# A change to a kernel

A Trainium2 kernel in raw Bass. Each change is traced through the code before it is run; then its result is given, and at the end why.

## The inputs

The reference program's inputs, by name, type and shape:

~~~text
x: float32 [16, 64, 512]
ctx_4096: float32 [16, 64, 512]
pos_BxS2: int32 [16, 64]
mask_BxSxS2_ik0: int32 [16, 64, 64]
L0_xattn_Wq: float32 [64, 64]
L0_xattn_bq: float32 [64]
L0_xattn_Wk: float32 [64, 64]
L0_xattn_bk: float32 [64]
L0_xattn_Wv: float32 [64, 64]
L0_xattn_bv: float32 [64]
L0_xattn_Wo: float32 [64, 64]
L0_xattn_bo: float32 [64]
L0_ffn_gate_w: float32 [512, 8]
L0_ffn_expert_w: float32 [8, 512, 512]
L1_ffn_gate_w: float32 [512, 8]
L1_ffn_up_w: float32 [512, 1024]
L1_ffn_down_w: float32 [1024, 512]
L1_ffn_fc1_w: float32 [512, 256]
L1_ffn_fc2_w: float32 [256, 512]
L1_ffn_expert_w: float32 [256, 256]
L1_ffn_ln_gamma: float32 [512]
L1_ffn_ln_beta: float32 [512]
L2_xattn_Wq: float32 [512, 4096]
L2_xattn_Wk: float32 [512, 1024]
L2_xattn_Wv: float32 [512, 1024]
L2_xattn_Wo: float32 [4096, 512]
L2_ffn_weight: float32 [512, 512]
L2_ffn_bias: float32 [512]
L2_ffn_centroids: float32 [64, 512]
L2_ffn_assignments: int32 [512]
L3_xattn_Wq: float32 [512, 512]
L3_xattn_bq: float32 [512]
L3_xattn_Wk: float32 [512, 512]
L3_xattn_bk: float32 [512]
L3_xattn_Wv: float32 [512, 512]
L3_xattn_bv: float32 [512]
L3_xattn_interference: float32 [16, 4, 4]
L3_xattn_amp: float32 [1]
L3_xattn_Wo: float32 [512, 512]
L3_xattn_bo: float32 [512]
L3_ffn_c1_w: float32 [16, 512]
L3_ffn_c2_w: float32 [1792, 16]
L3_ffn_w1: float32 [1792, 512]
L3_ffn_w2t: float32 [1792, 512]
~~~

## The kernel

This version passes the check below. Parts that the changes do not touch are left out, as marked.

~~~python
from contextlib import ExitStack
import numpy as np
import concourse.bass as bass
from concourse import mybir
F32 = mybir.dt.float32
F32R = mybir.dt.float32r
I32 = mybir.dt.int32
U32 = mybir.dt.uint32
ALU = mybir.AluOpType
ACT = mybir.ActivationFunctionType
AX = mybir.AxisListType.X
P = 128
B, S, D = 16, 64, 512
# ... lines 14 to 16 left out
HALF = N // 2
EPS = 1e-5
NEG = -1e9
H0, WIN = 8, 16
HD0 = S // H0
PADL = WIN // 2
KW = D + WIN - 1
# ... lines 24 to 52 left out
    at, cols = {}, 0
    for name, a in parts.items():
        at[name] = (cols, cols + a.shape[1])
# ... lines 56 to 109 left out
X, XT, CT, C, CONST = 0, 4096, 8192, 12288, 16384
CONST_AT = constants()[1]
NCONST = (max(b for _, b in CONST_AT.values()) + 7) // 8 * 8
SMALL = CONST + NCONST
R = (SMALL + 1024 + 7) // 8 * 8
WORDS = 53200
STAT, MEAN, RSTD, HALVES, NBIAS, W0 = SMALL, SMALL + 48, SMALL + 64, SMALL + 72, SMALL + 80, SMALL + 96
# ... lines 117 to 121 left out
    def __init__(self, sem, base=0, total=None):
        self.sem, self.base, self.total = sem, base, total
# ... lines 124 to 126 left out
class Machine:
    def __init__(self, nc, ctx, dram, out):
        self.nc, self.ctx, self.dram, self.out = nc, ctx, dram, out
        self.at = (nc.sbuf_base + 31) // 32 * 32
        self.A = self.buf("arena", 0, R)
        self.plain, self.split, self.words = None, None, 0
        self.bank = ctx.enter_context(nc.psum_tensor("banks", [P, 8, 512], F32))
# ... lines 134 to 138 left out
    def sem(self, name, total=None):
        if self.fresh:
            self.fresh -= 1
            s = Sem(self.ctx.enter_context(self.nc.semaphore(name)), 0, total)
        else:
            old = self.spare.pop(0)
            s = Sem(old.sem, old.base + old.total, total)
        if total:
            self.spare.append(s)
        return s
    def buf(self, name, at, words, dtype=F32):
        assert at + words <= WORDS and at % 8 == 0
        return self.nc.alloc_sbuf_tensor_at(name, [P, words], dtype, offset=self.at + 4 * at)
    def use(self, name, words, split=0):
        self.words = words
        self.plain = self.buf(name, R, words)
        self.split = self.buf(name + "_split", R + words, split, F32R) if split else None
    def f(self, at, n, *shape):
        if at < R:
            t = self.A[:, at:at + n]
        elif at < R + self.words:
            t = self.plain[:, at - R:at - R + n]
        else:
            return self.r(at, n, *shape).bitcast(F32)
        return shaped(t, shape)
    def r(self, at, n, *shape):
        at -= R + self.words
        assert at >= 0
        return shaped(self.split[:, at:at + n], shape)
    def const(self, name):
        lo, hi = CONST_AT[name]
        return self.A[:, CONST + lo:CONST + hi]
    def load(self, sp, to, src, sem, part=P):
        sp.dma_start(self.f(to, src.shape[-1])[0:part, :], src).then_inc(sem.sem, 16)
    def own(self, v, ins):
        ins.then_inc(self.vector_self.sem, 1)
        self.vector_own += 1
        v.wait_ge(*self.vector_self(self.vector_own))
    def moments(self, v, norm, t):
        f = self.f
        self.own(v, v.bn_stats(f(STAT + 6 * t, 6), f(X + t * D, D)))
        ins = v.bn_aggr(f(MEAN + 2 * t, 2), f(STAT + 6 * t, 6))
        if t % 4 == 3:
            self.own(v, ins)
            var = f(MEAN + 2 * (t - 3), 8, 4, 2)[:, :, 1]
            v.tensor_scalar(f(RSTD + t - 3, 4), var, EPS, None, ALU.add).then_inc(self.var_done.sem, 1)
    def rsqrt(self, g, norm):
        if norm == 0:
            g.wait_ge(*self.half_set(1))
        for h in range(2):
            self.rsqrt_half(g, norm, h)
    def rsqrt_half(self, g, norm, h):
        f = self.f
        g.wait_ge(*self.var_done(2 * norm + h + 1))
        g.tensor_tensor(f(RSTD + 4 * h, 4), f(RSTD + 4 * h, 4), f(HALVES, 4), ALU.pow).then_inc(self.rstd_done.sem, 1)
    def scale(self, v, norm, xn):
        f = self.f
        for t in range(NT):
            if t % 4 == 0:
                v.wait_ge(*self.rstd_done(2 * norm + t // 4 + 1))
            v.tensor_scalar(f(xn + t * D, D), f(X + t * D, D), f(MEAN + 2 * t, 1), f(RSTD + t, 1), ALU.subtract,
                            ALU.mult).then_inc(self.xn_done.sem, 1)
def mm(pe, dst, lhsT, rhs, k=0, n=1):
    return pe.matmul(dst, lhsT=lhsT, rhs=rhs, start=(k == 0), stop=(k == n - 1))
def mm3(pe, dst, lhsT, rhs, k, n):
    for x, (i, j) in enumerate(((0, 0), (0, 1), (1, 0))):
        s = pe.matmul(dst, lhsT=lhsT[i], rhs=rhs[j], start=(k == 0 and x == 0), stop=(k == n - 1 and x == 2))
    return s
def stay_busy(m, pe, b, n):
    for _ in range(n):
        mm(pe, m.bank[:, b, 0:256], m.const("ident"), m.A[:, CONST:CONST + 256])
def turn4(m, pe, b, src):
    for c in range(DC):
        s = pe.transpose(m.bank[:, b, c * P:(c + 1) * P], src[:, c * P:(c + 1) * P], m.const("ident"))
    return s
def spread(t, count, step, n):
    return bass.AP(t.tensor, t.offset, [list(t.ap[0]), [step, count], [1, n]])
def attn0(m):
    f, A, bank, dram = m.f, m.A, m.bank, m.dram
    m.use("window", 2 * NT * KW + (1 + WIN) * D, 2 * WIN * D)
    K0, V0 = R, R + NT * KW
# ... lines 220 to 226 stand in the diff
    pads_set, proj_mm, proj_out = (m.sem(n, k) for n, k in (("pads_set", 5), ("proj_mm", 24), ("proj_out", 24)))
    prod_v, prod_g, dots_mm, dots_out, max_done = (
        m.sem(n, k) for n, k in (("prod_v", 48), ("prod_g", 48), ("dots_mm", 128), ("dots_out", 16), ("max", 16)))
# ... lines 230 to 236 stand in the diff
    TURN = (0, 2, 1, 4, 6, 3, 7, 5)
    PAIRS = ((0, 2), (1, 3), (4, 6), (5, 7))
    todo = ([("k", t) for t in range(NT)] + [("v", t) for t in range(4)] + [("q", t) for t in range(NT)]
            + [("v", t) for t in range(4, NT)])
    place, ring = {}, 0
    for what, t in todo:
        if what == "k" and t < 5:
            place[what, t] = t
        elif what == "q" and t in Q_BANK:
            place[what, t] = Q_BANK[t]
        else:
            place[what, t], ring = 5 + ring % 3, ring + 1
    cuts = [slice(c * P, (c + 1) * P) for c in range(4)]
    scale0 = HD0 ** -0.5
    bias0 = f(W0 + 4 * P, 4)
    dots = f(DOTS, WIN * D, WIN, D)
    hi, lo = m.r(ATT, WIN * D, WIN, D), m.r(ATT + WIN * D, WIN * D, WIN, D)
    def over_w(at, cut):
        return f(at, D)[:, cut].unsqueeze(1).broadcast_to([P, WIN, P])
    def sync(sp):
        m.load(sp, W0, dram["w0"], w0_in)
        for h in range(2):
            m.load(sp, C + h * 2048, dram["c"][:, h * 2048:(h + 1) * 2048], c_in[h])
        for h in range(2):
            m.load(sp, X + h * 2048, dram["x"][:, h * 2048:(h + 1) * 2048], x_in[h])
        m.load(sp, CONST, dram["const"], const_in)
    def tensor(pe):
        pe.wait_ge(*w0_in(16))
        for n, (what, t) in enumerate(todo):
            b = place[what, t]
            earlier = [i for i in range(n) if place[todo[i]] == b]
            if earlier:
                pe.wait_ge(*proj_out(earlier[-1] + 1))
            if what == "q":
                pe.wait_ge(*m.xn_done(t + 1))
            else:
                pe.wait_ge(*c_in[t // 4](16))
            mm(pe, bank[:, b, :], f(W0 + "qkv".index(what) * P, P),
               f((XT if what == "q" else C) + t * D, D)).then_inc(proj_mm.sem, 1)
        pe.wait_ge(*const_in(16))
        pe.wait_ge(*proj_out(24))
        at = CONST + CONST_AT["selw"][0] + P - 16
        begun = set()
        for w in range(WIN):
            if w >= 3:
                pe.wait_ge(*max_done(w - 2))
            for t in TURN:
                if t in ON_G:
                    pe.wait_ge(*prod_g(w * 3 + ON_G.index(t) + 1))
                else:
                    pe.wait_ge(*prod_v(w * 3 + [t in ts for ts in ON_V].index(True) + 1))
                sel = A[:, at - 16 * (t % 2):at - 16 * (t % 2) + 32]
                second = (w, t // 2) in begun
                begun.add((w, t // 2))
                pe.matmul(bank[t // 2 * 32:t // 2 * 32 + 32, 5 + w % 3, :], lhsT=sel, rhs=f(PROD + t * D, D),
                          start=not second, stop=second).then_inc(dots_mm.sem, 1)
        for c, cut in enumerate(cuts):
            pe.wait_ge(*exp_done(c + 1))
            for w in range(WIN):
                s = mm(pe, bank[:, c, 0:P], m.const("ident"), dots[:, w, cut], w, WIN)
            s.then_inc(sum_mm.sem, 1)
        stay_busy(m, pe, 7, 22)
# ... lines 299 to 311 stand in the diff
            if n >= 2:
                pe.wait_ge(*av_done(n - 1))
            for x, part in enumerate((hi, lo)):
                for i, t in enumerate(PAIRS[p]):
                    rows = slice(t // 2 * 32, t // 2 * 32 + 32)
# ... lines 317 to 326 stand in the diff
                v.wait_ge(*m.rstd_done(t // 4 + 1))
            v.tensor_scalar(f(XT + t * D, D), f(X + t * D, D), f(MEAN + 2 * t, 1), f(RSTD + t, 1), ALU.subtract,
                            ALU.mult).then_inc(m.xn_done.sem, 1)
        def top(w):
            v.wait_ge(*dots_out(w + 1))
            if w:
                v.wait_ge(*max_done(w))
            else:
                v.wait_ge(*pads_set(5))
            v.tensor_tensor(f(TOP, D), bank[:, 5 + w % 3, :], f(TOP, D), ALU.max).then_inc(max_done.sem, 1)
        v.wait_ge(*x_in[0](16))
        for t in range(4):
            m.moments(v, 0, t)
        v.wait_ge(*x_in[1](16))
        m.moments(v, 0, 4)
        for t in range(4):
            scale(t)
        for t in range(5, NT):
            m.moments(v, 0, t)
        for t in range(4, NT):
            scale(t)
        v.wait_ge(*pads_set(4))
        for w in range(WIN):
            for i, ts in enumerate(ON_V):
                t, n = ts[0], len(ts)
                if w == 0:
                    v.wait_ge(*proj_out(todo.index(("q", ts[-1])) + 1))
                else:
                    v.wait_ge(*dots_mm(NT * (w - 1) + TURN.index(ts[-1]) + 1))
                step = ts[-1] - t
                v.tensor_tensor(spread(f(PROD + t * D, D), n, step * D, D), bank[:, Q_BANK[t]:Q_BANK[t] + n, :],
                                spread(f(K0 + t * KW + w, D), n, step * KW, D), ALU.mult).then_inc(prod_v.sem, 1)
                if i == 1 and w:
                    top(w - 1)
        top(WIN - 1)
        v.wait_ge(*max_done(WIN))
        for cut in cuts:
            v.tensor_tensor(dots[:, :, cut], dots[:, :, cut], over_w(TOP, cut), ALU.subtract).then_inc(sub_done.sem, 1)
        def divide(c):
            v.wait_ge(*sum_mm(c + 1))
            v.reciprocal(f(SUM, D)[:, cuts[c]], bank[:, c, 0:P]).then_inc(sum_done.sem, 1)
            v.wait_ge(*sum_done(c + 1))
            v.tensor_tensor(dots[:, :, cuts[c]], dots[:, :, cuts[c]], over_w(SUM, cuts[c]), ALU.mult).then_inc(att_done.sem, 1)
        def low(c):
            v.wait_ge(*hi_done(c + 1))
            v.tensor_tensor(lo[:, :, cuts[c]], dots[:, :, cuts[c]], hi[:, :, cuts[c]].bitcast(F32),
                            ALU.subtract).then_inc(low_done.sem, 1)
        divide(0)
        for c in range(1, 4):
            divide(c)
# ... lines 377 to 383 stand in the diff
                                       ALU.add).then_inc(add_done.sem, 1)
            for i, t in enumerate(PAIRS[p]):
                v.wait_ge(*add_done(2 * p + i + 1))
                m.moments(v, 1, t)
# ... lines 388 to 398 stand in the diff
        g.memset(f(HALVES, NT), -0.5).then_inc(m.half_set.sem, 1)
        for at in (K0, V0):
            kv = f(at, NT * KW, NT, KW)
            g.memset(kv[:, :, 0:PADL], 0.0).then_inc(pads_set.sem, 1)
            g.memset(kv[:, :, PADL + D:KW], 0.0).then_inc(pads_set.sem, 1)
        g.memset(f(TOP, D), -3e38).then_inc(pads_set.sem, 1)
        m.rsqrt(g, 0)
        g.wait_ge(*pads_set(4))
        for w in range(WIN):
            for t in ON_G:
                if w == 0:
                    g.wait_ge(*proj_out(todo.index(("q", t)) + 1))
                else:
                    g.wait_ge(*dots_mm(NT * (w - 1) + TURN.index(t) + 1))
# ... lines 413 to 421 stand in the diff
    def scalar(act):
        act.wait_ge(*w0_in(16))
        for n, (what, t) in enumerate(todo):
            act.wait_ge(*proj_mm(n + 1))
            b = bank[:, place[what, t], :]
            if what == "q":
                to = b if t in Q_BANK else f(XT + t * D, D)
            else:
                to = f((K0 if what == "k" else V0) + t * KW + PADL, D)
            j = "qkv".index(what)
            act.activation(to, b, ACT.Identity, bias=bias0[:, j:j + 1]).then_inc(proj_out.sem, 1)
        for w in range(WIN):
            act.wait_ge(*dots_mm(NT * (w + 1)))
            act.activation(f(DOTS + w * D, D), bank[:, 5 + w % 3, :], ACT.Copy).then_inc(dots_out.sem, 1)
        act.activation(seltr[:, :], f(CONST + CONST_AT["selt"][0], NT * P), ACT.Copy).then_inc(selt_done.sem, 1)
        for c, cut in enumerate(cuts):
            act.wait_ge(*sub_done(c + 1))
            act.activation(dots[:, :, cut], dots[:, :, cut], ACT.Exp, scale=scale0).then_inc(exp_done.sem, 1)
        for c, cut in enumerate(cuts):
            act.wait_ge(*att_done(c + 1))
            act.activation(hi[:, :, cut], dots[:, :, cut], ACT.Copy).then_inc(hi_done.sem, 1)
    m.end = add_done(NT)
    return tensor, vector, scalar, pool, sync
def gate_rows(m, act, mm_sem, mm_at, out_sem, to):
    for h in range(2):
        act.wait_ge(*mm_sem(mm_at + h + 1))
        act.activation(m.f(to + h * HALF, HALF)[0:E0, :], m.bank[0:E0, 4 + h, :], ACT.Copy).then_inc(out_sem.sem, 1)
def gate_turn(m, pe, rows_done, turned, to):
    pe.wait_ge(*rows_done(2))
    for t in range(NT):
        s = pe.transpose(m.bank[:, 7, t * E0:(t + 1) * E0], m.f(to + t * P, P)[0:E0, :], m.const("ident")[0:E0, 0:E0])
    s.then_inc(turned.sem, 1)
def ffn0(m):
    f, r, A, bank, dram = m.f, m.r, m.A, m.bank, m.dram
    LOT = DC * D
    XN, WREP = R, R + 4096
    GATE = R + 4096 + 128
    LOG = GATE + 32
    TOP8, IDX, TMP = LOG + 64, LOG + 128, LOG + 192
    STAGED = R + 6144
    XTS = R + 12288
    EXS = XTS + 8192
    GS = EXS + 4096
    m.use("experts", 12288, 16384)
    gate_in, ct_in = m.sem("gate0_in"), m.sem("ct_in")
    expert_in = [m.sem(f"expert_in{j}") for j in range(3)]
    xlo = m.sem("ffn0_xlo", NT)
    ghi, glo, gate_mm, rows_done, gate_turned = (
        m.sem(f"ffn0_{n}", k) for n, k in (("ghi", 1), ("glo", 1), ("gate_mm", 2), ("rows", 2), ("gturned", 1)))
    gap_done, frac_done, wrep_done = m.sem("ffn0_gap", 1), m.sem("ffn0_frac", 1), m.sem("ffn0_wrep", 1)
    ehi, elo, expert_mm = (m.sem(f"ffn0_{n}", k) for n, k in (("ehi", E0), ("elo", E0), ("expert_mm", E0 * NT)))
    x_done = m.sem("ffn0_x")
    m.nmax_done, m.ke_done = m.sem("attn1_nmax", NT), m.sem("attn1_ke", NT)
    m.staged_free, m.products = elo(E0), expert_mm(E0 * NT)
    KE = XN
    start = m.end
    xs = [r(XTS + x * DC * N, DC * N, DC, N) for x in (0, 1)]
    m.ct_in = ct_in
    def es(e, c):
        return [r(EXS + e % 2 * 2 * LOT + x * LOT + c * D, D) for x in (0, 1)]
    def sync(sp):
        sp.wait_ge(*start)
        m.load(sp, GATE, dram["gate0"], gate_in)
        for e in range(3):
            m.load(sp, STAGED + e * LOT, dram["expert0"][:, e * LOT:(e + 1) * LOT], expert_in[e])
        m.load(sp, CT, dram["ct"], ct_in)
        for e in range(3, E0):
            sp.wait_ge(*elo(e - 2))
            m.load(sp, STAGED + e % 3 * LOT, dram["expert0"][:, e * LOT:(e + 1) * LOT], expert_in[e % 3])
    def tensor(pe):
        pe.wait_ge(*start)
        for t in range(NT):
            pe.wait_ge(*m.xn_done(8 + t + 1))
            if t >= 4:
                pe.wait_ge(*xlo(t - 3))
            turn4(m, pe, t % 4, f(XN + t * D, D)).then_inc(m.turned.sem, 1)
        pe.wait_ge(*xlo(NT))
        pe.wait_ge(*glo(1))
        for h in range(2):
            for c in range(DC):
# ... lines 502 to 505 left out
        for e in range(E0):
            pe.wait_ge(*elo(e + 1))
            for t in range(NT):
                if e:
                    pe.wait_ge(*x_done((e - 1) * NT + t + 1))
                elif t == 7:
# ... lines 512 to 515 left out
    def vector(v):
# ... lines 517 to 535 left out
        m.own(v, v.tensor_scalar(f(TMP + 8, NT), f(TMP, NT), 1.0, None, ALU.add))
# ... lines 537 to 545 left out
        v.tensor_tensor(f(WREP, 64, E0, NT), pick[0], pick[1], ALU.add).then_inc(wrep_done.sem, 1)
# ... lines 547 to 549 left out
        for e in range(E0):
            for t in range(NT):
                v.wait_ge(*expert_mm(e * NT + t + 1))
                x = f(X + t * D, D)
                v.scalar_tensor_tensor(x, bank[:, t, :], f(WREP + e * NT + t, 1), x, ALU.mult, ALU.add).then_inc(x_done.sem, 1)
# ... lines 555 to 597 left out
GATEH, GATEL, LOG1, TOP1, RW1, NMAX1, KSUM1 = (W0 + x for x in (0, 32, 64, 128, 192, 200, 208))
def attn1(m):
    f, A, bank, dram = m.f, m.A, m.bank, m.dram
# ... lines 601 to 620 left out
    wide_mm, q_done, o_mm, x_done = (m.sem(f"attn1_{n}", NT) for n in ("wide_mm", "q", "o_mm", "x"))
# ... lines 622 to 627 left out
    def tensor(pe):
# ... lines 629 to 637 left out
        for t in range(NT):
# ... lines 639 to 642 left out
            for c in range(DC):
                s = mm(pe, bank[:, 2 + t % 2, 0:P], f(KET + c * N + t * P, P), f(CT + c * N + t * P, P), c, DC)
            s.then_inc(kv_mm.sem, 1)
        for t in range(NT):
            at = CONST + CONST_AT["selw"][0] + P - 16 - 16 * (t % 2)
            pe.wait_ge(*xe_done(t + 1))
            s = mm(pe, bank[t // 2 * 32:t // 2 * 32 + 32, 4, :], A[:, at:at + 32], f(XN + t * D, D), t % 2, 2)
        s.then_inc(sums_mm.sem, 1)
        pe.wait_ge(*lat_in(16))
        for j in range(NL):
            for k in range(NL):
                s = mm(pe, bank[:, 6 + j, :], f(EXT + k * LAT1 + j * P, P), f(FC2 + k * D, D), k, NL)
            s.then_inc(prod_mm.sem, 1)
        pe.wait_ge(*rsum_done(1))
        def widen(t):
# ... lines 658 to 660 left out
            mm(pe, bank[:, t % 2, :], A[:, at:at + P], f(KE, D)).then_inc(wide_mm.sem, 1)
        def mix(c, k):
            if k == 0 and c >= 2:
                pe.wait_ge(*mix_out(c - 1))
            s = mm(pe, bank[:, 5 - c % 2, :], f(FC1T + k * D + c * P, P), f(PROD1 + k * D, D), k, NL)
# ... lines 666 to 670 left out
        for t in range(NT):
# ... lines 672 to 676 left out
            mm(pe, bank[:, 6 + t % 2, :], f(KV + t * P, P), f(XN + t * D, D)).then_inc(o_mm.sem, 1)
            mix(t // NL, t % NL)
    def vector(v):
# ... lines 680 to 690 left out
        def query(t):
            v.wait_ge(*wide_mm(t + 1))
# ... lines 693 to 695 left out
        for t in range(NT):
# ... lines 697 to 700 left out
            v.tensor_tensor(x, bank[:, 6 + t % 2, :], x, ALU.add).then_inc(x_done.sem, 1)
# ... lines 702 to 718 left out
        for hi, at, done in ((ups[0], UP, up_hi), (downs[0], DOWN, down_hi)):
# ... lines 720 to 751 left out
def ffn1(m):
    f, bank, dram = m.f, m.bank, m.dram
# ... lines 754 to 758 left out
    SQ, BETA = (W0 + 256, R + 33280), C + 3584
# ... lines 760 to 856 left out
    def vector(v):
# ... lines 858 to 887 left out
        v.tensor_tensor(f(RW, NT), top[:, :, 0], top[:, :, 1], ALU.add).then_inc(rw_done.sem, 1)
        for n in range(1, NU1):
            square(n)
        def total(t):
# ... lines 892 to 894 left out
            v.tensor_tensor(y, bank[:, t % 4, :], y, ALU.add).then_inc(ln_var.sem, 1)
# ... lines 896 to 898 left out
            v.tensor_scalar(f(RSTD + t, 1), f(MEAN + 2 * t + 1, 1), EPS, None, ALU.add).then_inc(ln_var.sem, 1)
# ... lines 900 to 902 left out
        def final(t):
# ... lines 904 to 906 left out
            v.tensor_tensor(x, y_of(t), x, ALU.add).then_inc(x_done.sem, 1)
            v.wait_ge(*x_done(t + 1))
            m.moments(v, 4, t)
        def positions():
# ... lines 911 to 913 left out
            m.own(v, v.tensor_tensor(pos, pos, wrap, ALU.add))
# ... lines 915 to 919 left out
            m.own(v, v.tensor_scalar(keep, fill, -1.0, 1.0, ALU.mult, ALU.add))
# ... lines 921 to 978 left out
    def pool(g):
# ... lines 980 to 983 left out
        def beta(t):
            x = f(X + t * D, D)
            g.tensor_tensor(x, x, f(BETA, D), ALU.add).then_inc(beta_done.sem, 1)
# ... lines 987 to 1025 left out
def attn2(m):
    f, r, bank, dram, nc = m.f, m.r, m.bank, m.dram, m.nc
    STG_Q, STG_O, STG_KV = R, R + 2048, R + 4096
    QT, SC = XT, C + 2048
# ... lines 1030 to 1032 left out
    KT = CONST + CONST_AT["selt"][0]
# ... lines 1034 to 1039 left out
    NB = 4
# ... lines 1041 to 1067 left out
    def group_load(sp, g, lo, hi, to, sem):
        sp.dma_start(f(to, hi - lo), dram["attn2"][g, :, lo:hi]).then_inc(sem.sem, 16)
# ... lines 1070 to 1085 left out
    def tensor(pe):
# ... lines 1087 to 1093 left out
        def take(u):
            if u not in at_ring and u[0] == "k":
                pe.wait_ge(*score_read(2 * u[1] - 1 + u[2]))
            elif u not in at_ring:
                pe.wait_ge(*turn_out(4 * u[1] - 3 + u[2]))
            elif at_ring[u] >= NB:
                old = ring[at_ring[u] - NB]
                if old[0] == "v":
                    pe.wait_ge(*bank_a(2 * old[1] + old[2] + 1))
                else:
                    vector_has(pe, old)
            return bank[:, place(u), :]
        def k_rows(g, h):
            to = take(("k", g, h, 0))
            for c in range(DC):
                s = mm(pe, to, f(STG_KV + g % 2 * 1024 + c * D2, D2), f(CT + c * N + h * HALF, HALF), c, DC)
            s.then_inc(use_mm.sem, 1)
        def q_rows(g, q, h, between=None, pieces=False):
            to = take(("q", g, q, h))
            for c in range(DC):
                if pieces and c % 2 == 0:
                    pe.wait_ge(*wq_lo(2 * g - 1 + c // 2))
                s = mm3(pe, to, [w[:, c * QH2 * D2 + q * D2:][:, 0:D2] for w in wqs],
# ... lines 1117 to 1121 left out
        def v_rows(g, h):
            to = take(("v", g, h, 0))
            for t in range(4):
                for c in range(DC):
                    s = mm(pe, to[:, t * P:(t + 1) * P], f(CT + c * N + (4 * h + t) * P, P),
                           f(STG_KV + g % 2 * 1024 + DC * D2 + c * D2, D2), c, DC)
            s.then_inc(use_mm.sem, 1)
        def score(h, c):
            for bb, hp in [(bb, hp) for bb in range(8) for hp in range(2)][4 * c:4 * c + 4]:
                at = (bb // 2 * 4 + hp * 2 + bb % 2) * 64
                s = mm(pe, bank[:, 4 + at // 512, at % 512:at % 512 + 64],
# ... lines 1133 to 1148 left out
        def apply(g, h):
            for k in range(2):
# ... lines 1151 to 1153 left out
                for bp in (2 * k, 2 * k + 1):
                    for b2, to in enumerate(pair):
                        rows = slice(b2 * 64, b2 * 64 + 64)
                        s = mm(pe, to[:, (bp % 2) * 256:(bp % 2 + 1) * 256], vn[rows, (4 * h + bp) * P:(4 * h + bp + 1) * P],
# ... lines 1158 to 1160 left out
        def output(g, t, h):
            vector_has(pe, ("a", g, h, 1 if t < 2 else 3))
            to = take(("o", g, t, h))
            for q in range(QH2):
                s = mm3(pe, to, [x[:, q, t * P:(t + 1) * P] for x in ats], [w[:, q * D:(q + 1) * D] for w in wos], q, QH2)
# ... lines 1166 to 1224 left out
    def vector(v):
# ... lines 1226 to 1240 left out
        def rotary_add(u):
            i, h = at_turn[u], u[2] if u[0] == "k" else u[3]
            rot, qc = f(ROT + i % 2 * HALF, HALF), f(QC + i % 2 * HALF, HALF)
            if u[0] == "k":
                to = f(KT + h * HALF, HALF)
            else:
                to = f(QT + h * QH2 * HALF, QH2 * HALF, 8, QH2, S)[:, :, u[2], :]
# ... lines 1248 to 1250 left out
            v.tensor_tensor(to, qc, rot, ALU.add).then_inc(rot_add.sem, 1)
# ... lines 1252 to 1254 left out
        def softmax_top(g, h):
# ... lines 1256 to 1263 left out
            m.own(v, v.tensor_tensor(s4, s4, mn, ALU.add))
            m.own(v, v.tensor_reduce(top, rows, axis=AX, op=ALU.max))
            v.tensor_tensor(rows, rows, top.unsqueeze(2).broadcast_to([P, 16, 64]), ALU.subtract).then_inc(sub_done.sem, 1)
        def softmax_sum(g, h):
            rows, tot = f(SC + h * 1024, 1024, 16, 64), f(SOFT + 32 * h + 16, 16)
            v.wait_ge(*exp_done(2 * g + h + 1))
            m.own(v, v.tensor_reduce(tot, rows, axis=AX, op=ALU.add))
# ... lines 1271 to 1280 left out
        def output_add(g, t, h):
# ... lines 1282 to 1284 left out
            v.tensor_tensor(x, bank[:, place(u), :], x, ALU.add).then_inc(bank_v.sem, 1)
# ... lines 1286 to 1328 left out
    def scalar(act):
# ... lines 1330 to 1332 left out
        for j, to in ((0, COS), (1, SIN)):
            for h in range(2):
                act.wait_ge(*rope_mm(2 * j + h + 1))
                act.activation(to[:, h * HALF:(h + 1) * HALF], bank[:, 4 + 2 * j + h, :], ACT.Copy).then_inc(rope_out.sem, 1)
# ... lines 1337 to 1440 left out
C1S, C1H = W0, W0 + 384
MIX, SI, BVB = R + 11296, R + 8736, R + 6144
def ffn2(m):
    f, bank, dram = m.f, m.bank, m.dram
# ... lines 1445 to 1465 left out
    def tensor(pe):
# ... lines 1467 to 1476 left out
        for t in range(NT):
            for c in range(DC):
                s = mm(pe, bank[:, 7, t * NCL:(t + 1) * NCL], f(XT + c * N + t * P, P), f(CENT + c * NCL, NCL), c, DC)
        s.then_inc(dots_mm.sem, 1)
        def dense(t):
            if t >= 4:
                pe.wait_ge(*y_done(t - 3))
            for c in range(DC):
                s = mm(pe, bank[:, t % 4, :], f(XT + c * N + t * P, P), f(WT + c * D, D), c, DC)
# ... lines 1486 to 1489 left out
        for t in range(NT):
            s = mm(pe, bank[0:NCL, 6, 0:1], f(DT + t * NCL, NCL), f(ONES, 1), t, NT)
# ... lines 1492 to 1495 left out
        mm(pe, bank[:, 5, :], f(QSEL + 32, P)[0:NCL, :], f(AHOT, D)[0:NCL, :]).then_inc(rsel_mm.sem, 1)
        for t in range(3, NT):
            dense(t)
    def vector(v):
# ... lines 1500 to 1505 left out
        m.own(v, v.tensor_tensor(f(ASG, D), f(ASG, D), f(AHOT, D), ALU.add))
# ... lines 1507 to 1510 left out
        for T in range(DC):
# ... lines 1512 to 1515 left out
            v.tensor_tensor(mix, mix, m.const("ident"), ALU.add)
# ... lines 1517 to 1525 left out
        m.own(v, v.tensor_reduce(top8, dt, axis=AX, op=ALU.add))
# ... lines 1527 to 1535 left out
        def with_bias(t):
# ... lines 1537 to 1539 left out
            v.tensor_tensor(f(YS[t % 2], D), bank[:, t % 4, :], f(CENT + DC * NCL, D), ALU.add).then_inc(y_done.sem, 1)
        with_bias(0)
        for t in range(NT):
# ... lines 1543 to 1546 left out
            v.scalar_tensor_tensor(x, f(YS[t % 2], D), f(QSEL + t, 1), x, ALU.mult, ALU.add).then_inc(x_done.sem, 1)
# ... lines 1548 to 1571 left out
def attn3(m):
    f, A, bank, dram = m.f, m.A, m.bank, m.dram
    BQK, BKM, BVS = R + 8760, R + 8768, R + 6656
    FW = {"k": R + 24576, "q": R + 26624, "v": R + 28672}
    KX, QT, VN, OT, XN = R + 12288, R + 16384, C, R + 20480, R + 20480
    VX, PT, VD, W1 = R + 26624, R + 8832, R, R
    ONE, INV, KRAW = W0 + 768, R + 10880, R + 11296
# ... lines 1579 to 1612 left out
    def tensor(pe):
# ... lines 1614 to 1618 left out
        for i, w in enumerate("vkq"):
            for c in range(DC):
# ... lines 1621 to 1623 left out
                for T in range(DC):
                    to, mix = bank[:, 4 + n % 4, T * P:(T + 1) * P], f(MIX + T * P, P)
                    if w == "v":
                        to, mix = to.rearrange("p (h m d) -> p h m d", h=4, m=M3), by_state(MIX + T * P)
                    s = mm(pe, to, f(W3 + "qkv".index(w) * 2048 + T * D + c * P, P), mix)
                s.then_inc(fold_mm.sem, 1)
        pe.wait_ge(*fold_out(12))
        for j in range(8):
            mm(pe, bank[:, 6, j:j + 1], f(MIX + j % DC * P, P), f(SM3 + j, 1))
        for T in range(DC):
            s = mm(pe, bank[:, 7, T * P:(T + 1) * P].rearrange("p (h m d) -> p h m d", h=4, m=M3),
# ... lines 1635 to 1637 left out
        for t in range(NT):
            if t >= 6:
                pe.wait_ge(*bias_out(2))
            for c in range(DC):
                s = mm(pe, bank[:, t, :], f(CT + c * N + t * P, P), f(FW["v"] + c * D, D), c, DC)
            s.then_inc(vn_mm.sem, 1)
        def k_rows(T, h, b, chunks):
            for c in chunks:
                s = mm(pe, bank[:, b, :], f(FW["k"] + c * D + T * P, P), f(CT + c * N + h * HALF, HALF), c, DC)
            if chunks[-1] == DC - 1:
                s.then_inc(k_mm.sem, 1)
        def q_rows(i):
# ... lines 1650 to 1652 left out
            for c in range(DC):
                s = mm(pe, bank[:, 4 + i % 4, :], f(FW["q"] + c * D + T * P, P), f(XT + c * N + h * HALF, HALF), c, DC)
# ... lines 1655 to 1666 left out
        def score(j):
# ... lines 1668 to 1674 left out
            for p in range(2):
                for b2 in range(2):
                    b = 4 * u + 2 * p + b2
                    for h in range(4):
                        rows = slice(32 * h, 32 * h + 32)
                        s = mm(pe, bank[b2 * S:(b2 + 1) * S, h, p * 256:(p + 1) * 256], f(QT + T * N + b * S, S)[rows, :],
# ... lines 1681 to 1692 left out
        def times_v(j):
# ... lines 1694 to 1702 left out
            for p in range(2):
                for b2 in range(2):
                    b = 4 * u + 2 * p + b2
                    for a in range(2):
                        for h in range(4):
                            mm(pe, bank[32 * h:32 * h + 32, 6, (2 * p + b2) * S:(2 * p + b2 + 1) * S],
                               f(VX + (b * 2 + a) * P + 32 * h, 32), f(PT + (h * 4 + p * 2 + a) * P + b2 * S, S), a, 2)
            for p in range(2):
                for a in range(2):
                    for h in range(4):
                        s = mm(pe, bank[32 * h:32 * h + 32, 6, 256 + p * P:256 + (p + 1) * P], f(ONE + 32 * a, 32),
# ... lines 1714 to 1725 left out
        for j in range(NU):
# ... lines 1727 to 1734 left out
            if n < 2 * DC:
# ... lines 1736 to 1738 left out
                elif j % 2:
# ... lines 1740 to 1744 left out
    def vector(v):
# ... lines 1746 to 1750 left out
        for t in range(NT):
            v.wait_ge(*vn_mm(t + 1))
            v.tensor_tensor(f(VN + t * D, D), bank[:, t, :], f(BVS, D), ALU.add).then_inc(vn_out.sem, 1)
# ... lines 1754 to 1836 left out
    def pool(g):
        g.memset(f(ONE, 64), 0.0).then_inc(zero_set.sem, 1)
        for t in range(NT):
            x = f(X + t * D, D)
            g.wait_ge(*m.xn_done(40 + t + 1))
            g.tensor_tensor(x, x, f(SM3 + 29, D), ALU.add).then_inc(bo_done.sem, 1)
# ... lines 1843 to 1854 left out
        def keys(T, h):
            g.wait_ge(*k_raw(2 * T + h - 1))
            g.wait_ge(*score_mm(UN * (T - 1) + 2 * h + 2))
            for k in range(M3):
                s = g.tensor_scalar(f(KX + h * 2048, 2048, 8, M3, S)[:, :, k, :], f(KRAW, HALF, 8, S),
                                    m.const("is_m")[:, k:k + 1], f(BKM + T * M3 + k, 1), ALU.mult, ALU.add)
# ... lines 1861 to 1867 left out
def ffn3(m):
    f, bank, dram = m.f, m.bank, m.dram
# ... lines 1870 to 1887 left out
    hturned, ht_hi, ht_lo, out_mm, x_done = (m.sem(f"ffn3_{n}") for n in ("hturned", "ht_hi", "ht_lo", "out_mm", "x"))
# ... lines 1889 to 1898 left out
    def tensor(pe):
        pe.wait_ge(*m.wo3_in(16))
        def project(t):
# ... lines 1902 to 1904 left out
            for c in range(DC):
                s = mm(pe, bank[:, t % 4, :], f(OT + c * N + t * P, P), f(WO3 + c * D, D), c, DC)
# ... lines 1907 to 1920 left out
        def inter(u):
# ... lines 1922 to 1924 left out
            mm(pe, bank[:, u % 2, 0:wd], low[0:96, t * P:(t + 1) * P], c2s[0:96, j * D:j * D + wd]).then_inc(inter_mm.sem, 1)
# ... lines 1926 to 1933 left out
        def out(w):
# ... lines 1935 to 1938 left out
            elif j == 0 and t:
# ... lines 1940 to 1945 left out
            s.then_inc(out_mm.sem, 1)
# ... lines 1947 to 1981 left out
    def vector(v):
        v.wait_ge(*c1_hi(1))
        v.tensor_tensor(c1s[1][:, :], f(C1S, DC * 96), c1s[0][:, :].bitcast(F32), ALU.subtract).then_inc(c1_lo.sem, 1)
        def add_wo(t):
# ... lines 1986 to 1988 left out
            v.tensor_tensor(x, bank[:, t % 4, :], x, ALU.add).then_inc(wo_add.sem, 1)
# ... lines 1990 to 2042 left out
        def h_low(w):
# ... lines 2044 to 2046 left out
            if w >= 2:
                v.wait_ge(*out_mm(w - 1))
# ... lines 2049 to 2057 left out
        for u in range(2, NU + 2):
# ... lines 2059 to 2065 left out
            if units[u - 2][1] == 3:
                t = units[u - 2][0]
                x = f(X + t * D, D)
                v.wait_ge(*out_mm(u - 1))
                v.tensor_tensor(x, bank[:, 6 + t % 2, :], x, ALU.add).then_inc(x_done.sem, 1)
    def scalar(act):
# ... lines 2072 to 2107 left out
        for w in range(NU):
# ... lines 2109 to 2111 left out
            if w >= 2:
                act.wait_ge(*out_mm(w - 1))
# ... lines 2114 to 2168 left out
~~~

## The check

Each version is built for the chip and then run in the instruction-level simulator with its race detector on. The run must end, and the outputs must be finite and agree with the reference within bounds. A version can fail by a data race, a semaphore race, a deadlock, NaN or inf, wrong values, a read of memory that it has not written, or a refusal by the build. The simulator fills memory that was never written with NaN and refuses most reads of bytes that still belong to an earlier tile.

## Change 1, to the kernel above

~~~diff
--- before.py
+++ after.py
@@ -220,7 +220,8 @@
     TOP, PROD = V0 + NT * KW, CT
     DOTS = TOP + D
     ATT = DOTS + WIN * D
-    AV, SLOTS, SUM = DOTS, 8, PROD + 2048
+    SLOTS, SUM = [DOTS + j * 2 * D for j in range(8)] + [K0 + j * 2 * D for j in range(4)], PROD + 2048
+    NS, NQ = len(SLOTS), WIN // 4
     seltr = m.buf("selt_split", CT, NT * P, F32R)
     w0_in, const_in = m.sem("w0_in", 16), m.sem("const_in", 16)
     x_in, c_in = [m.sem(f"x_in{h}", 16) for h in range(2)], [m.sem(f"c_in{h}", 16) for h in range(2)]
@@ -230,7 +231,8 @@
     sub_done, exp_done, sum_mm, sum_done, att_done, hi_done, low_done = (
         m.sem(n, 4) for n in ("sub", "exp0", "sum_mm", "sum_done", "att", "att_hi", "att_low"))
     selt_done, wide_mm, av_done, pair_done, out_mm = (
-        m.sem(n, k) for n, k in (("selt_done", 1), ("wide_mm", 64), ("av_done", 64), ("pair_done", 32), ("out0_mm", 32)))
+        m.sem(n, k) for n, k in (("selt_done", 1), ("wide_mm", 64), ("av_done", 64), ("pair_done", 32), ("out0_mm", 16)))
+    four_done = m.sem("four_done")
     add_done = m.sem("add0_done", NT)
     ON_V, ON_G = ((0, 2), (4, 6), (7,)), (1, 3, 5)
     Q_BANK = {0: 0, 2: 1, 4: 2, 6: 3, 7: 4}
@@ -299,13 +301,12 @@
         pe.wait_ge(*selt_done(1))
         pe.wait_ge(*low_done(4))
         def to_out(k):
-            p = k // 8
-            pe.wait_ge(*pair_done(k + 1))
-            if k % 8 == 0 and p >= 2:
+            p = k // NQ
+            pe.wait_ge(*four_done(16 * (k + 1)))
+            if k % NQ == 0 and p >= 2:
                 pe.wait_ge(*add_done(2 * (p - 1)))
             for i in range(2):
-                s = mm(pe, bank[:, 4 + p % 2 * 2 + i, :], f(W0 + 3 * P, P), f(AV + (2 * k % SLOTS * 2 + i) * D, D),
-                       k % 8, 8)
+                s = mm(pe, bank[:, 4 + p % 2 * 2 + i, :], f(W0 + 3 * P, P), f(SLOTS[4 * k % NS] + i * D, D), k % NQ, NQ)
             s.then_inc(out_mm.sem, 1)
         for n in range(4 * WIN):
             p, w = n // WIN, n % WIN
@@ -317,10 +318,10 @@
                     s = pe.matmul(bank[:, n % 2 * 2 + i, :], lhsT=seltr[rows, t * P:(t + 1) * P], rhs=part[rows, w, :],
                                   start=x == 0, stop=x == 1)
             s.then_inc(wide_mm.sem, 1)
-            if n % 2 and n >= 5:
-                to_out((n - 5) // 2)
-        to_out(30)
-        to_out(31)
+            if n % 4 == 1 and n >= 9:
+                to_out((n - 9) // 4)
+        to_out(14)
+        to_out(15)
     def vector(v):
         def scale(t):
             if t % 4 == 0:
@@ -377,7 +378,7 @@
             low(c - 1)
         low(3)
         def add(p):
-            v.wait_ge(*out_mm(8 * (p + 1)))
+            v.wait_ge(*out_mm(NQ * (p + 1)))
             for i, t in enumerate(PAIRS[p]):
                 x = f(X + t * D, D)
                 v.scalar_tensor_tensor(x, bank[:, 4 + p % 2 * 2 + i, :], bias0[:, 3:4], x, ALU.add,
@@ -388,11 +389,17 @@
         for n in range(4 * WIN):
             p, w = n // WIN, n % WIN
             v.wait_ge(*wide_mm(n + 1))
-            if n >= SLOTS:
-                v.wait_ge(*out_mm((n - SLOTS) // 2 + 1))
-            v.tensor_tensor(f(AV + n % SLOTS * 2 * D, 2 * D, 2, D), bank[:, n % 2 * 2:n % 2 * 2 + 2, :],
+            if n >= NS:
+                old = n - NS
+                if old % 4 == 0:
+                    v.wait_ge(*out_mm(old // 4 + 1))
+                elif old % 4 == 2:
+                    v.wait_ge(*four_done(16 * (old // 4 + 1)))
+                else:
+                    v.wait_ge(*pair_done(old // 2 + 1))
+            v.tensor_tensor(f(SLOTS[n % NS], 2 * D, 2, D), bank[:, n % 2 * 2:n % 2 * 2 + 2, :],
                             spread(f(V0 + PAIRS[p][0] * KW + w, D), 2, 2 * KW, D), ALU.mult).then_inc(av_done.sem, 1)
-            if w == 7 and p:
+            if w == 11 and p:
                 add(p - 1)
         add(3)
     def pool(g):
@@ -413,9 +420,12 @@
                 g.tensor_tensor(f(PROD + t * D, D), f(XT + t * D, D), f(K0 + t * KW + w, D),
                                 ALU.mult).then_inc(prod_g.sem, 1)
         for k in range(2 * WIN):
-            at = AV + 2 * k % SLOTS * 2 * D
+            to, other = (f(SLOTS[(2 * k + x) % NS], 2 * D) for x in (0, 1))
             g.wait_ge(*av_done(2 * k + 2))
-            g.tensor_tensor(f(at, 2 * D), f(at, 2 * D), f(at + 2 * D, 2 * D), ALU.add).then_inc(pair_done.sem, 1)
+            g.tensor_tensor(to, to, other, ALU.add).then_inc(pair_done.sem, 1)
+            if k % 2:
+                g.wait_ge(*pair_done(k + 1))
+                g.dma_start(f(SLOTS[(2 * k - 2) % NS], 2 * D), to, accum_op=ALU.add).then_inc(four_done.sem, 16)
             if k == 27:
                 m.rsqrt_half(g, 1, 0)
         m.rsqrt_half(g, 1, 1)
~~~

### Trace

1. Hunks in order.
 - AV and the count SLOTS=8 go. SLOTS becomes 12 addresses: 8 in DOTS, 4 in K0. NS=12, NQ=4.
 - out_mm's total goes from 32 to 16, and `four_done = m.sem("four_done")` is new, with no total.
 - `to_out` handles groups of four products, waits on four_done, and reads `SLOTS[4 * k % NS]`.
 - Calls to `to_out` move to n%4==1, n>=9, with 14 and 15 as the tail.
 - `add` waits for NQ*(p+1).
 - The product loop gets three kinds of slot-reuse wait, and `add(p-1)` moves to w==11.
 - Pool adds pairs; on odd k it issues an accumulating DMA between slots that increments four_done by 16.

2. Space. Slots 0 to 7 cover DOTS to DOTS+8192, exactly WIN*D=8192 words. Slots 8 to 11 cover K0 to K0+4096, inside NT*KW=8*527=4216, so V0 is untouched. `use` is unchanged. The arena does not grow.

3. Is K0 free when slot 8 is written at n=8? Its last readers are the w=15 products on vector and pool. TensorE waits on prod_v and prod_g before each dots matmul, scalar waits `dots_mm(NT * (w + 1))`, and vector waits dots_out(16) in `top(WIN - 1)`. That chain precedes n=8. DOTS is last read by `low`; TensorE's `low_done(4)` wait comes before wide_mm(1), and vector waits for that at n=0. Both regions are free.

4. Arithmetic of the groups. Products 0..3 are in slots 0..3. k=0 adds slot 1 into slot 0, and k=1 adds slot 3 into slot 2. The DMA then has source slot 2 and destination `SLOTS[(2 * k - 2) % NS]`= slot 0. to_out(0) reads slot 0. Middle: k=7 has source slot 14%12=2 and destination slot 0; to_out(3) reads 12%12=0. Last: k=31 has source slot 62%12=2 and destination slot 0; to_out(15) reads 60%12=0. Indices agree. Sixteen calls give out_mm 16, matching its new total, and NQ*4=16 for add(3).

5. Reuse of a slot. At n=12, old=0: wait out_mm(1), the reader of slot 0. At n=13, old=1: pair_done(1), the reader of slot 1. At n=14, old=2: four_done(16), for DMA 0, which reads slot 2. At n=15, old=3: pair_done(2), the reader of slot 3. At n=63, old=51, pair_done(26), and pair k=25 read products 50 and 51. Every slot has a wait naming its last reader, provided four_done(16*j) really means that DMA j-1 has landed.

6. Can the loops block? to_out(0) comes after wide product n=9, which needs av_done(8); vector reaches n=11 without needing out_mm. At n=16 vector needs out_mm(2), issued at TensorE n=13, which needs av_done(12). add(0) at n=27 waits out_mm(4), issued at n=21. to_out(8) at n=41 needs add_done(2), from n=27. to_out(12) at n=57 needs add_done(4), from add(1) at n=43. Pool's `rsqrt_half` at k=27 needs var_done(3), from t=3 in add(1), while k=27 itself needs av_done(56). No cycle.

7. Is the new DMA legal? `accum_op=ALU.add` is issued on the gpsimd queue, and the Trainium skill's DMA page makes per-element accumulate the software-generated path's feature. Both sides are fp32, 128 partitions, SBUF. Before issue, `g.wait_ge(*pair_done(k + 1))` covers the adds that wrote both source and destination, on the same engine. Operands are settled.

8. Does anything hold one accumulating DMA until the previous one ends? All sixteen increment four_done by 16. Pool at k=1 issues DMA 0, then runs k=2 (waits av_done(6)) and k=3 (waits av_done(8), then pair_done(4)), then issues DMA 1. None of these waits names four_done. Vector supplies av_done up to 12 with no slot wait, because n>=NS begins at 12. So DMAs 0, 1 and even 2 (k=5, av_done(12)) can be in flight together.

9. What does `pe.wait_ge(*four_done(16))` in to_out(0) then see? The DMA page states that a gpsimd DMA's +16 is sixteen separate +1 writes from engines that finish independently. It also says that with two DMAs in flight on one semaphore, a wait for a multiple of 16 can pass before the earlier transfer has landed. DMA 0 at 12 plus DMA 1 at 4 makes 16 while part of slot 0 lacks the second pair's sum. The wait can thus be met by different increments. Queue placement does not close this, since the page gives no order between DMAs across the 16 engines.

10. Do later waits close it? Vector's four_done(16) at n=14, old=2, has the same defect: slot 2 could be overwritten while DMA 0 still reads it. From n=12 on, vector waits out_mm(1), which rests on the same ambiguous wait. In the steady state DMA j+1 still needs only products 4j+4 to 4j+7, which the 12 slots allow ahead of DMA j's end. By contrast, other loads in the printed code take a semaphore each (`x_in[h]`, `c_in[h]`) or rotate (`expert_in[e % 3]`) behind a consumer's wait.

11. four_done also takes one semaphore from the fresh/spare supply, shifting later reuse by one. The fresh count stands in left-out lines, so this stays undecided. With no total it is never handed on itself, and its own base is handled by `Sem`.

12. Weighing. Slot layout, counts and absence of deadlock hold. The fault met first is four_done: overlapping DMAs share one counter, so the wait for 16 does not identify DMA 0. A race detector should report this as a semaphore race, ahead of or instead of the data race on slot 0 that follows from it. If the simulator treats same-queue DMAs as completing in order, the version would run clean. The forecast is a semaphore race on four_done.

Verdict before the run: it fails with a semaphore race (chance of passing: 22 in 100).

### Result

The version failed with a semaphore race.

~~~text
SemaphoreRace: Pool (I-1508) increments semaphore 133:four_done from 16 to 32 and is not ordered after PE (I-530)'s wait for it >= 16, which can be met by Pool (I-1502) (incremented it to 16) and also by this update: on hardware the wait may pass after either.
~~~

## Trying a fix

Steps 8 and 9 found this fault. Pool I-1502 is DMA 0, which takes 133:four_done to 16. Pool I-1508 is DMA 1, from 16 to 32. PE I-530 is the wait in `to_out(0)`. Each DMA's issue must follow its predecessor's full count.

~~~diff
--- before.py
+++ after.py
@@ -426,4 +426,6 @@
             if k % 2:
                 g.wait_ge(*pair_done(k + 1))
+                if k > 1:
+                    g.wait_ge(*four_done(16 * (k // 2)))
                 g.dma_start(f(SLOTS[(2 * k - 2) % NS], 2 * D), to, accum_op=ALU.add).then_inc(four_done.sem, 16)
             if k == 27:
~~~

DMA j is issued at k=2j+1 after a wait for 16*j, so its increments follow all those that earlier waits on PE and vector counted. The last wait is for 240 and the final total stays 256. DMA j-1 was already issued and waits for nothing, so no cycle appears. The remaining risk is the extra semaphore: it shifts reuse through `spare`, and a later section in left-out lines could then show a second race. Chance of passing: 85 in 100.

The patched version passed the check.

The pass confirms that Pool's added wait for `16 * (k // 2)` removes the race, and the check found no second one; the patched version was not run on a chip. The patch cures the fault and gives up any overlap between successive accumulating DMAs. "Each DMA's issue must follow its predecessor's full count" is too strong: issue after TensorE's wait on that count, or separate semaphores for DMAs in flight together, would also do.

## Why change 1 failed

The deciding rule is the message's: a wait for at least a count is unsafe when it can also be met by a further increment that is ordered neither after the wait nor after the increments it counted. The Trainium skill's DMA page gives the mechanism behind it. Before the change `to_out` waited on `pair_done`, raised by Pool's in-order adds with no DMA. By the DMA page a chip could be harmed too: `to_out(0)` could read slot 0 before the second pair's sum lands (not run).

The trace in hindsight. The forecast was right, and by the real cause: steps 8 and 9 decided it. Step 12's escape, a simulator that takes same-queue DMAs as completing in order, did not arise: the counts in the message follow one run, but the detector did not take DMA 1's increment as ordered after DMA 0's. Step 8's "even 2" leaves out a gate: av_done(12) needs wide_mm(12), which TensorE issues after `to_out(0)`. DMA 2 can therefore join DMA 0 only once the faulty wait has passed early. Step 11 rested on left-out lines; the patched version keeps the one extra semaphore and passes, so the shifted reuse did no harm. Step 10's second wait, vector's at n=14, has the same weakness, and Pool's added wait covers it as well.

To carry over. When a change puts successive DMAs on one semaphore, check that the next DMA cannot be issued before the previous one's full count has arrived or every wait on that count has passed. If it can, that count does not identify a transfer. Order the next DMA's issue after the full count or after every wait on that count, or use enough semaphores that reuse falls behind those waits.
